# A change to a kernel

A Trainium2 kernel in Tile for eight cores. Each change is traced through the code before it is run; then its result is given, and at the end why.

## The inputs

From the reference program:

~~~python
kernel_name = 'mk_xattn_seq_d1_seqx_r4_890192'
~~~

The reference program's inputs, by name, type and shape, before any split over the cores:

~~~text
x: bfloat16 [4, 1024, 256]
ctx_768: bfloat16 [4, 64, 192]
L0_xattn_Wq1: bfloat16 [256, 1024]
L0_xattn_Wk1: bfloat16 [256, 1024]
L0_xattn_Wv1: bfloat16 [256, 1024]
L0_xattn_Wo1: bfloat16 [1024, 256]
L0_xattn_bo1: bfloat16 [256]
L0_xattn_Wq2: bfloat16 [256, 1024]
L0_xattn_Wk2: bfloat16 [192, 1024]
L0_xattn_Wv2: bfloat16 [192, 1024]
L0_xattn_Wo2: bfloat16 [1024, 256]
L0_xattn_bo2: bfloat16 [256]
L0_xattn_Wp: bfloat16 [256, 2048]
L0_xattn_bp: bfloat16 [2048]
L0_xattn_W2: bfloat16 [1024, 256]
L0_xattn_b2: bfloat16 [256]
L0_xattn_g1: bfloat16 [256]
L0_xattn_be1: bfloat16 [256]
L0_xattn_g2: bfloat16 [256]
L0_xattn_be2: bfloat16 [256]
L0_xattn_g3: bfloat16 [256]
L0_xattn_be3: bfloat16 [256]
~~~

## The kernel

This version passes the check below. Parts that the changes do not touch are left out, as marked.

~~~python
import re
from contextlib import contextmanager
import concourse.bass as bass
import concourse.tile as tile
from concourse import mybir
from concourse.libnrt import PhysicalAddress, get_dma_mask_from_physical
from concourse.masks import make_identity
from concourse.kernels.custom_comms.operand import DstId, remote_transfer
BF = mybir.dt.bfloat16
F32 = mybir.dt.float32
ALU = mybir.AluOpType
ACTF = mybir.ActivationFunctionType
POOL = mybir.EngineType.Pool
PRE = "L0_xattn_"
D = 256
HEADS = 16
HP = HEADS // 2
CTXD = 192
NKEY2 = 64
FF = 1024
TOK = 512
EPS = 1e-5
SCALE = 0.125
PIECES = [[0], [1], [2, 3], [4, 5, 6, 7]]
# ... lines 25 to 55 stand in the diff
def input_shard_spec():
    return {
        "x": (("core_a", "core_b"), "hbm", None),
        "ctx_768": (("core_a", "core_b"), None, None),
        PRE + "Wq2": (None, "hbm"),
        PRE + "Wk2": (None, "hbm"),
        PRE + "Wv2": (None, "hbm"),
        PRE + "Wo2": ("hbm", None),
    }
class Op:
    def __init__(self, chain, engs, deps, fn, alloc=None, free=None, kind=None, tiled=False):
        self.chain, self.engs, self.deps, self.fn = chain, engs, [d for d in deps if d], fn
        self.alloc, self.free, self.kind, self.tiled = alloc, free, kind, tiled
class Chain:
    def __init__(self, name, sink):
        self.name, self.sink, self.psum, self.tiles = name, sink, {}, {}
    def add(self, engs, deps=(), fn=None, **kw):
        op = Op(self.name, {engs[0]: engs[1]} if isinstance(engs, tuple) else engs, deps, fn, **kw)
        self.sink.append(op)
        return op
def PE(us):
    return ("PE", us)
def DVE(us):
    return ("DVE", us)
def ACT(us):
    return ("ACT", us)
def GP(us):
    return ("POOL", us)
def either(dve, act):
    return {"DVE": dve, "ACT": act}
WAIT = "WAIT"
# ... lines 87 to 90 left out
class Kernel:
    def __init__(self, tc, ins, outs):
        self.tc = tc
        self.nc = tc.nc
        self.w = {k[len(PRE):]: v for k, v in ins.items() if k.startswith(PRE)}
        self.x = ins["x"]
        self.ctx = ins["ctx_768"]
        self.out = outs[0]
    def load(self, eng, name, shape, src):
        t = self.cp.tile(shape, BF, name=name)
        eng.dma_start(out=t[:], in_=src)
        return t
    def loads(self):
        nc, w, cp = self.nc, self.w, self.cp
        sp, act = nc.sync, nc.scalar
        self.xt = cp.tile([128, 4, D], BF, name="xt")
# ... lines 107 to 112 stand in the diff
        self.Wk = cp.tile([128, 2, 1024], BF, name="Wk")
        self.Wq = cp.tile([128, 2, 1024], BF, name="Wq")
        self.Wv = cp.tile([128, 2, 1024], BF, name="Wv")
        self.lnp = {}
        def col(eng, nm, n):
            t = cp.tile([128, n], BF, name="c_" + nm)
            eng.dma_start(out=t[:], in_=w[nm].rearrange("(k p) -> p k", p=128))
            if nm[0] == "g" or nm[:2] == "be":
                f = cp.tile([128, n], F32, name="f_" + nm)
                (nc.scalar.copy if nm[-1] == "1" else nc.gpsimd.tensor_copy)(f[:], t[:])
                t = f
            self.lnp[nm] = t
        def row(eng, nm):
            t = cp.tile([128, D], BF, name="r_" + nm)
            eng.dma_start(out=t[:], in_=w[nm][:].partition_broadcast(128))
            self.lnp[nm] = t
        sp.dma_start(out=self.Wk[:, :, 0:256], in_=wk[:, :, 0:256])
        act.dma_start(out=self.Wq[:, :, 0:256], in_=wq[:, :, 0:256])
        col(act, "g1", 2)
        col(act, "be1", 2)
        sp.dma_start(out=self.Wv[:, :, 0:256], in_=wv[:, :, 0:256])
# ... lines 134 to 139 stand in the diff
        t = self.cp.tile(shape, BF, name=name)
        v = t[0:1, 0, 0:1] if len(shape) == 3 else t[0:1, 0:1]
        self.nc.gpsimd.tensor_copy(v, gate)
        return t
# ... lines 144 to 159 stand in the diff
        nc, w = self.nc, self.w
        sp = nc.sync
        def big(nm, k, n):
            t = self.gated(nm, [128, k, n], gate)
            sp.dma_start(out=t[:], in_=w[nm].rearrange("(k p) n -> p k n", p=128))
            return t
        self.Wo1 = big("Wo1", 8, D)
        self.row(sp, "bo2")
        self.col(sp, "g2", 2)
        self.col(sp, "be2", 2)
        self.col(sp, "g3", 2)
        self.col(sp, "be3", 2)
        self.col(sp, "bp", 16)
        sp.dma_start(out=self.bpr[0:4], in_=w["bp"].rearrange("(g l p) -> l g p", l=4, p=128))
        self.row(sp, "b2")
        self.Wp = big("Wp", 2, 2048)
        self.W2 = big("W2", 8, D)
# ... lines 177 to 183 stand in the diff
        return pool.tile(shape, dt, name=tag, tag=tag, bufs=1)
    def evac(self, dst, src):
        (self.nc.scalar.copy if self.on == "ACT" else self.nc.vector.tensor_copy)(dst, src)
    def ln_stats(self, src, tag):
        nc, wp = self.nc, self.wp
        n = len(src)
        st = wp.tile([128, 2, 6], F32, name=f"st_{tag}", bufs=1)
        mv = wp.tile([128, 2, 2], F32, name=f"mv_{tag}", bufs=1)
        ve = wp.tile([128, 2], F32, name=f"ve_{tag}", bufs=1)
        rs = wp.tile([128, 2], F32, name=f"rs_{tag}", bufs=1)
        for i in range(n):
            nc.vector.bn_stats(st[:, i, :], src[i])
# ... lines 196 to 203 left out
    def ln_norm(self, lst):
        src, mv, rs, _, tag = lst
        xns = []
        for i, x in enumerate(src):
            xn = self.wp.tile([128, D], BF, name=f"xn_{tag}", bufs=2)
# ... lines 209 to 211 left out
    def ln_T(self, xns, gname, bname, dst, dcol):
        nc = self.nc
        n = len(xns)
        for i0 in range(0, n, 2):
            m = min(2, n - i0)
            pt = self.ps([128, 2, m, 128], BF)
            for i in range(m):
                for kt in range(2):
                    nc.tensor.transpose(pt[:, kt, i, :], xns[i0 + i][:, kt * 128:(kt + 1) * 128], self.ident[:])
            for kt in range(2):
                d, v = dst[:, kt, dcol + i0 * 128:dcol + (i0 + m) * 128], pt[:, kt].rearrange("p i t -> p (i t)")
                gc, bc = self.lnp[gname][:, kt:kt + 1], self.lnp[bname][:, kt:kt + 1]
                if kt and self.wide:
# ... lines 225 to 227 left out
    def proj_ops(self, pi):
        nc = self.nc
        hps = PIECES[pi]
        n = len(hps)
        Ko, Vo = self.K[pi][0], self.V[pi][0]
        ch = Chain(f"proj{pi}", self.ops)
        add, P = ch.add, ch.psum
        def mm(W, hp, key):
            c = slice(hp * 128, (hp + 1) * 128)
            P[key] = p = self.ps([128, TOK])
            for kt in range(2):
                nc.tensor.matmul(p[:], W[:, kt, c], self.hT[:, kt, :], start=(kt == 0), stop=(kt == 1))
        def one(W, dst, hp, key):
            m = add(PE(0.53), [], lambda: mm(W, hp, key), alloc=key)
            return add(either(0.62, 0.48), [m], lambda: self.evac(dst, P[key][:]), free=key)
        def q():
            for hp in hps:
                self.have["Q", hp] = one(self.Wq, self.QT[:, hp, :], hp, f"q{hp}")
        if pi == 0:
            q()
        done = []
        for k, hp in enumerate(hps):
            e = one(self.Wk, Ko[:, k, :], hp, f"k{hp}")
            self.have["K", hp, 0] = e
            done.append(e)
        per = 4 // n
        c = slice(hps[0] * 128, (hps[-1] + 1) * 128)
        def mv(it):
            P["v"] = p = self.ps([128, 512])
            for j in range(per):
                for kt in range(2):
                    nc.tensor.matmul(p[:, j * n * 128:(j + 1) * n * 128],
                                     self.hT[:, kt, (it + j) * 128:(it + j + 1) * 128], self.Wv[:, kt, c],
                                     start=(kt == 0), stop=(kt == 1))
            P["v", it] = p
        def ev(it):
            self.evac(
# ... lines 265 to 267 left out
        for it in range(0, 4, per):
            m = add(PE(0.53), [], lambda it=it: mv(it), alloc=f"v{it}")
            vs.append(add(either(0.62, 0.48), [m], lambda it=it: ev(it), free=f"v{it}"))
        vdone = vs[-1] if len(vs) == 1 else add((WAIT, 0.0), vs)
        snd = add(GP(0.5), done + vs, lambda: self.send_piece(pi))
        arr = self.have["arr", pi] = add((WAIT, 2.6 if pi < 3 else 4.0), [snd])
        for hp in hps:
            self.have["K", hp, 1] = arr
            self.have["V", hp, 0] = vdone
            self.have["V", hp, 1] = arr
        if pi:
            q()
    def send_piece(self, pi):
        self.send_pair(self.cc.sems[pi], (self.K[pi], self.V[pi]), 2)
    def send_pair(self, sem, parts, split):
        tc, cc = self.tc, self.cc
        for arm in tc.SwitchCoreId([POOL], n=128):
            me = arm.pa.phys
            pa = PhysicalAddress.from_phys(me ^ 1)
            mask = get_dma_mask_from_physical(me, me ^ 1)
            engs = [e for e in range(16) if mask >> e & 1]
            assert len(engs) == 16
            tr = []
            for i, (s, d) in enumerate(parts):
                s, d = flat(s), flat(d)
                eng = engs[i::split]
                tr.append(remote_transfer(
                    dst_ids=[DstId(rid=pa.rid, pnc=pa.pnc)],
                    dma_engine_mask=sum(1 << e for e in eng),
                    remote_sem=sem.sem, src=s, dst=d))
            cc.remote_dma_fused(tr)
        cc.wait_inc(sem, 16, acquire=[d[:] for _, d in parts])
    def qk(self, st):
        hp, c0, nit, t = st["hp"], st["c0"], st["nit"], st["t"]
        nc = self.nc
        pi = next(i for i, p in enumerate(PIECES) if hp in p)
        k = PIECES[pi].index(hp)
# ... lines 305 to 307 left out
        q0 = c0 * 128
        S = st["S"] = self.pS.tile([128, 2, 512], F32, name=st["tag"], tag=st["tag"], bufs=1)
        for l in range(per):
            half, jj = divmod(t * per + l, 4)
            Kp = self.K[pi][half]
            for h in range(2):
                nc.tensor.matmul(
                    S[:, h, l * W:(l + 1) * W],
                    Kp[h * 64:(h + 1) * 64, k, jj * 128:(jj + 1) * 128],
                    self.QT[h * 64:(h + 1) * 64, hp, q0:q0 + W], start=True, stop=True)
    def exp(self, st):
        P = st["P"] = self.wp.tile([128, 2, 512], BF, name="P", bufs=4)
        self.nc.scalar.activation(P[:], st["S"][:], ACTF.Exp, scale=SCALE)
    def av(self, st):
        t, k, nit = st["t"], st["k"], st["nit"]
        nc = self.nc
        P = st["P"]
# ... lines 325 to 328 left out
        O = self.O
        for l in range(per):
            half, jj = divmod(t * per + l, 4)
            Vp = self.V[st["pi"]][half]
# ... lines 333 to 343 left out
    def attention_ops(self):
        nc, wp = self.nc, self.wp
        ch = Chain("att", self.ops)
        add, have = ch.add, self.have
        steps = []
        for ci, (c0, nit) in enumerate(CHUNKS):
            for hp in range(8):
                for t in range(2 * nit):
                    n = len(steps)
                    steps.append(dict(hp=hp, ci=ci, c0=c0, nit=nit, t=t, u=n % 4, un=n // 4, tag=f"S{n % 2}",
# ... lines 354 to 357 left out
        for n, st in enumerate(steps):
            hp, ci, un = st["hp"], st["ci"], st["un"]
            half = st["t"] // st["nit"]
            qs.append(add(PE(0.27), [have["Q", hp], have["K", hp, half], back(qs, 1), back(es, 2)],
                          lambda st=st: self.qk(st), alloc=("S", n), tiled=True))
            es.append(add(ACT(0.9), [qs[-1], back(es, 1), back(avs, 4)], lambda st=st: self.exp(st),
                          free=("S", n), kind="exp"))
            avs.append(add(PE(0.27), [es[-1], have["V", hp, half], back(avs, 1)], lambda st=st: self.av(st),
                           alloc=("O", un) if st["u"] == 0 else None, tiled=True))
# ... lines 367 to 378 left out
            def norm(U=U):
                U["on"] = wp.tile([128, 4, 64], BF, name="on", bufs=4)
                (nc.vector if self.on == "DVE" else nc.gpsimd).tensor_tensor(
                    U["on"][:], U["Os"][:, :, 0:64], U["rl"].unsqueeze(2).to_broadcast([128, 4, 64]), op=ALU.mult)
            def turn(U=U):
                U["pt"] = self.ps([128, 2, 128], BF)
                for i in range(2):
                    nc.tensor.transpose(U["pt"][:, i, :],
                                        U["on"][:, 2 * i:2 * i + 2, :].rearrange("p h e -> p (h e)"), self.ident[:])
            def put(U=U, st=st, hp=hp, ci=ci):
                if ci not in oT:
                    oT[ci] = wp.tile([128, 8, 256], BF, name="oT", bufs=3)
                pt = U["pt"]
                if st["nit"] == 2:
                    self.evac(oT[ci][:, hp, :], pt[:].rearrange("p i t -> p (i t)"))
                else:
                    self.evac(oT[ci][:, hp - 1:hp + 1, 0:128], pt[:])
            u0s.append(add(DVE(0.34), [avs[-1], back(u3s, 3)], lambda j=join: j(0), free=("O0", un)))
            u1 = add(DVE(0.34), [u0s[-1]], lambda j=join: j(1), free=("O1", un))
            u2 = add(DVE(0.1), [u1], recip)
            u3s.append(add({"DVE": 0.34, "POOL": 0.6}, [u2, back(ts, 4)], norm))
            ts.append(add(PE(0.14), [u3s[-1]], turn, alloc=("T", un)))
            e = add(either(0.2, 0.3), [ts[-1]], put, free=("T", un))
            for h in ([hp] if st["nit"] == 2 else [hp - 1, hp]):
# ... lines 403 to 426 stand in the diff
                c = slice(hp * 128, (hp + 1) * 128)
                nc.tensor.matmul(p[:, hp, :], self.Wk2[:, 0, c], ctxT[:, 0, :], start=True, stop=False)
                nc.tensor.matmul(p[:, hp, :], self.Wk2[:, 1, c], ctxT[:, 1, :], start=False, stop=True)
# ... lines 430 to 436 stand in the diff
            nc.tensor.matmul(p[:], ctxTT[:, 1, :], self.Wv2[:, 1, :], start=False, stop=True)
        def ev():
            pv = P["v"][:].rearrange("p (k h e) -> p k h e", h=2, e=64)
# ... lines 440 to 469 stand in the diff
        have["Wo1"], have["Wp"], have["W2"] = (add((WAIT, us), [gate]) for us in (3.5, 6.5, 8.0))
    def c_ops(self, ti, oT, oi, direct, safe=False):
        nc, wp = self.nc, self.wp
        oc = slice(oi * 128, (oi + 1) * 128)
        ch = Chain(f"c{ti}", self.ops)
        add, P = ch.add, ch.psum
        have = {} if safe else self.have
        Wo1, Wp, W2, cross = (have.get(k) for k in ("Wo1", "Wp", "W2", "cross"))
        def tile(nm, shape, dt=BF, tag=None):
            tag = f"{tag or nm}_{ti}"
            if tag not in ch.tiles or ch.tiles[tag][0] != nm:
                ch.tiles[tag] = nm, wp.tile(shape, dt, name=tag, tag=tag, bufs=1)
            return ch.tiles[tag][1]
        def norm(x, extra, dep):
            src = {}
            def stats():
                src["l"] = self.ln_stats([x()], ti)
            def scale():
                src["x"] = self.ln_norm(src["l"])
            s0 = add(DVE(0.8), [dep], stats)
            s1 = add(GP(0.5), [s0], lambda: self.ln_pow(src["l"]))
            s2 = add(DVE(0.33), [s1], scale)
            more = add(GP(0.62), [s2], lambda: nc.gpsimd.tensor_tensor(x(), x(), self.lnp[extra][:], op=ALU.add))
            return src, s2, more
        def turn(src, gname, bname, hT, dep, lb):
            def mm():
                P["t"] = self.ps([128, 2, 128], BF)
                for kt in range(2):
                    nc.tensor.transpose(P["t"][:, kt, :], src["x"][0][:, kt * 128:(kt + 1) * 128], self.ident[:])
            def ev(kt):
                gc, bc = self.lnp[gname][:, kt:kt + 1], self.lnp[bname][:, kt:kt + 1]
                if self.on == "ACT":
                    nc.scalar.activation(hT()[:, kt, :], P["t"][:, kt, :], ACTF.Identity, bias=bc, scale=gc)
                else:
                    nc.vector.tensor_scalar(hT()[:, kt, :], P["t"][:, kt, :], gc, bc, ALU.mult, ALU.add)
            t = add(PE(0.14), [dep], mm, alloc=lb)
            return [add(either(0.26, 0.35), [t], lambda: ev(0), free=lb),
                    add(either(0.26, 0.35), [t], lambda: ev(1), free=lb)]
        def x2():
            return tile("x2", [128, D], F32)[:]
        def x3():
            return tile("x3", [128, D], F32)[:]
        def wo1(lo, hi):
            if lo == 0:
                P["a"] = self.ps([128, D])
            for hp in range(lo, hi):
                nc.tensor.matmul(P["a"][:], oT()[:, hp, oc], self.Wo1[:, hp, :], start=(hp == 0), stop=(hp == 7))
        heads = [have.get(("oT", ti, hp)) for hp in range(8)]
        if ti == 3:
            a1 = add(PE(0.8), heads[:6] + [Wo1], lambda: wo1(0, 6), alloc="a1")
            a1 = add(PE(0.27), [a1] + heads[6:], lambda: wo1(6, 8))
        else:
            a1 = add(PE(1.07), heads + [Wo1], lambda: wo1(0, 8), alloc="a1")
        a2 = add(DVE(0.35), [a1, have.get(("xb", ti))],
                 lambda: nc.vector.tensor_tensor(x2(), P["a"][:], self.xb[:, ti, :], op=ALU.add), free="a1")
# ... lines 525 to 528 left out
        def P2():
            return tile("P2", [128, 8, 128], tag="PG")
        def s2(t):
            P[t] = p = self.ps([128, 4, 128])
            for l in range(4):
                for kt in range(2):
                    nc.tensor.matmul(p[:, l, :], self.A[t][:, kt, l * 128:(l + 1) * 128], h2T()[:, kt, :],
                                     start=(kt == 0), stop=(kt == 1))
        def ex(t):
            nc.scalar.activation(P2()[:, t * 4:(t + 1) * 4, :], P[t][:], ACTF.Exp, scale=SCALE)
        if safe:
            e = [add(PE(1), hs, lambda: self.cross_safe(h2T(), P2()))] * 2
        else:
            e = []
            for t in range(2):
                m = add(PE(0.53), hs + [cross], lambda t=t: s2(t), alloc=t)
                e.append(add(ACT(0.48), [m], lambda t=t: ex(t), free=t, kind="exp"))
        def o2():
            return tile("o2", [128, 8, 2, 64])
        def av2(h0, n):
            P[h0 + 8] = p = self.ps([128, 2 * n, 65])
            for j in range(n):
                nc.tensor.matmul(p[:, 2 * j:2 * j + 2, :], P2()[:, h0 + j, :], self.V2[(h0 + j) // 4][:, (h0 + j) % 4],
                                 start=True, stop=True)
        def nrm(h0, n):
            p = P[h0 + 8]
            o = 64 + ti * 16 + 2 * h0
# ... lines 556 to 560 left out
        for h0, n in ((0, 3), (3, 3), (6, 2)):
            m = add(PE(0.2), e[:1] if h0 == 0 else e, lambda h0=h0, n=n: av2(h0, n), alloc=h0 + 8)
            os.append(add(DVE(0.6), [m], lambda h0=h0, n=n: nrm(h0, n), free=h0 + 8))
# ... lines 564 to 566 left out
        def to2():
            P["o"] = pt = self.ps([128, 8, 128], BF)
            for hp in range(8):
                nc.tensor.transpose(pt[:, hp, :], o2()[:, hp].rearrange("p h e -> p (h e)"), self.ident[:])
        def eo2(g):
            s = slice(g * 4, (g + 1) * 4)
            self.evac(o2T()[:, s], P["o"][:, s])
        m = add(PE(0.53), os, to2, alloc="o")
        eo = [add(either(0.34, 0.48), [m], lambda: eo2(0), free="o"),
              add(either(0.34, 0.48), [m], lambda: eo2(1), free="o")]
        def wo2():
            P["a"] = self.ps([128, D])
            for hp in range(8):
                nc.tensor.matmul(P["a"][:], o2T()[:, hp, :], self.Wo2[hp // 4][:, hp % 4, :], start=(hp == 0), stop=(hp == 7))
        m = add(PE(1.07), eo, wo2, alloc="a2")
        dep = add(DVE(0.35), [m, more], lambda: nc.vector.tensor_tensor(x3(), P["a"][:], x2(), op=ALU.add), free="a2")
# ... lines 583 to 590 left out
        def ff(f, biased=False):
            P[f + 20] = p = self.ps([128, 4, 128])
# ... lines 593 to 595 left out
            for l in range(4):
                for kt in range(2):
                    nc.tensor.matmul(p[:, l, :], self.Wp[:, kt, (f + l) * 128:(f + l + 1) * 128], h3T()[:, kt, :],
                                     start=(kt == 0 and not biased), stop=(kt == 1 and (l == 3 or not biased)))
        def gate(t):
# ... lines 601 to 607 left out
        def w2(t):
            if t == 0:
                P["a"] = self.ps([128, D])
            for kt in range(t * 4, t * 4 + 4):
                nc.tensor.matmul(P["a"][:], u()[:, kt, :], self.W2[:, kt, :], start=(kt == 0), stop=(kt == 7))
        def yo():
            P["y"] = tile("y", [128, D])
            nc.vector.tensor_tensor(P["y"][:], P["a"][:], x3(), op=ALU.add)
        us = []
        if direct:
            gs = []
            for t in range(2):
                m = add(PE(0.8), hs + [Wp], lambda t=t: ff(8 + t * 4, True), alloc=28 + 4 * t)
                gs.append(add(ACT(0.48), [m], lambda t=t: gate(t), free=28 + 4 * t, kind="gelu"))
            for t in range(2):
                m = add(PE(0.8), hs + [Wp], lambda t=t: ff(t * 4, True), alloc=20 + 4 * t)
                us.append(add(DVE(0.62), [m, gs[t]], lambda t=t: glu(t), free=20 + 4 * t))
        else:
            ms = []
            for dst, f0 in ((gl, 8), (u, 0)):
                for t in range(2):
                    f = f0 + t * 4
                    m = add(PE(0.53), hs + [Wp], lambda f=f: ff(f), alloc=f + 20)
                    ms.append(add(DVE(0.62), [m], lambda dst=dst, t=t, f=f: bias(dst, t, f), free=f + 20))
            g = add(ACT(0.95), ms, lambda: nc.scalar.activation(gl()[:], gl()[:], ACTF.Gelu), kind="gelu")
            us = [add(DVE(0.62), [g], lambda: nc.vector.tensor_tensor(u()[:], gl()[:], u()[:], op=ALU.mult))] * 2
        m0 = add(PE(0.53), [us[0], W2], lambda: w2(0), alloc="a3")
        m1 = add(PE(0.53), [m0, us[1]], lambda: w2(1))
        y = add(DVE(0.35), [m1, more], yo, free="a3", kind="y")
        add(GP(0.3), [y], lambda: (self.gather_safe if safe else self.gather)(ti, P["y"]))
# ... lines 638 to 648 stand in the diff
        T = {}
        def compare():
            T["t"] = t = wp.tile([128, 128], F32, name="ok0", bufs=1)
            T["ok"] = ok = wp.tile([128, 128], F32, name="ok1", bufs=1)
            nc.gpsimd.tensor_scalar(t[:], self.rl[:], SAFE_LO, None, ALU.is_ge)
            nc.gpsimd.tensor_scalar(ok[:], self.rl[:], SAFE_HI, None, ALU.is_le)
            nc.gpsimd.tensor_tensor(ok[:], ok[:], t[:], op=ALU.mult)
        def lowest():
            T["low"] = wp.tile([128, 1], F32, name="okm", bufs=1)
            nc.vector.tensor_reduce(T["low"][:], T["ok"][:], axis=mybir.AxisListType.X, op=ALU.min)
        def send():
            fl = wp.tile([128, 2], BF, name="okf", bufs=1)
            nc.gpsimd.tensor_scalar(fl[:], T["low"][:].to_broadcast([128, 2]), -1.0, 1.0, ALU.mult, ALU.add)
            sem = cc.sems[len(PIECES) + 4]
            inc = cc.remote_dma_broadcast_einops(self.flags[:], fl[:], remote_sem=sem, repeat="R p f -> S p R f")
            cc.wait_inc(sem, inc, acquire=[self.flags[:]])
        c = add(GP(0.9), self.cross_done, compare)
        add(GP(0.4), [add(DVE(0.2), [c], lowest)], send)
    def unsafe(self):
        nc, cp = self.nc, self.cp
        m = cp.tile([1, 1], F32, name="flm")
        i = cp.tile([1, 1], mybir.dt.int32, name="fli")
# ... lines 671 to 674 left out
    def cross_safe(self, h2T, P2):
        nc, wp = self.nc, self.wp
        S = self.pS.tile([128, 2, 512], F32, name="S", tag="S", bufs=2)
        for g in range(2):
            for kt in range(2):
                nc.tensor.matmul(S[:, g, :], h2T[:, kt, :], self.A[g][:, kt, :],
                                 start=(kt == 0), stop=(kt == 1))
        Sv = S[:].rearrange("p g (h k) -> p (g h) k", k=64)
# ... lines 683 to 688 left out
        pt = self.ps([128, 8, 128], BF)
        for hp in range(8):
            nc.tensor.transpose(pt[:, hp, :], Pt[:, hp * 128:(hp + 1) * 128], self.ident[:])
        nc.vector.tensor_copy(P2[:], pt[:])
    def gather_safe(self, ti, y):
        nc, cc = self.nc, self.cc
        g, sem = self.gsafe[ti], cc.sems[len(PIECES) + 5 + ti]
        inc = cc.remote_dma_broadcast_einops(g[:], y[:], remote_sem=sem, repeat="R p f -> S p R f")
        cc.wait_inc(sem, inc, acquire=[g[:]])
        ov = self.out.rearrange("b n d -> (b n) d").rearrange("(r t p) d -> p r t d", r=8, p=128)
        nc.sync.dma_start(out=ov[:, :, ti, :], in_=g[:])
    def redo(self):
        nc, wp = self.nc, self.wp
        self.wide = False
        for ti in range(4):
            oT = wp.tile([128, 8, 128], BF, name="oTs", bufs=1)
            for hp in range(8):
                pi = next(i for i, p in enumerate(PIECES) if hp in p)
                k = PIECES[pi].index(hp)
                on = wp.tile([128, 2, 64], BF, name="ons", bufs=2)
                for h in range(2):
                    r = slice(h * 64, (h + 1) * 64)
                    S = self.pS.tile([128, 2, 512], F32, name="S", tag="S", bufs=2)
                    for half in range(2):
                        nc.tensor.matmul(S[:, half, :], self.QT[r, hp, ti * 128:(ti + 1) * 128],
                                         self.K[pi][half][r, k, :], start=True, stop=True)
                    Sv = S[:].rearrange("p a b -> p (a b)")
# ... lines 716 to 720 left out
                    pt = self.ps([128, 8, 128], BF)
                    for j in range(8):
                        nc.tensor.transpose(pt[:, j, :], Pt[:, j * 128:(j + 1) * 128], self.ident[:])
                    PT = wp.tile([128, 8, 128], BF, name="PTs", bufs=2)
                    nc.vector.tensor_copy(PT[:], pt[:])
                    O = self.po.tile([128, 65], F32, name="O0", tag="O0", bufs=1)
                    for j in range(8):
                        nc.tensor.matmul(O[:], PT[:, j, :],
                                         self.V[pi][j // 4][:, j % 4, (k * 2 + h) * 65:(k * 2 + h + 1) * 65],
# ... lines 730 to 733 left out
                pt = self.ps([128, 128], BF)
                nc.tensor.transpose(pt[:], on[:].rearrange("p h e -> p (h e)"), self.ident[:])
                nc.vector.tensor_copy(oT[:, hp, :], pt[:])
            self.ops = []
            self.c_ops(ti, lambda: oT, 0, True, safe=True)
            for op in self.ops:
                self.on = next(iter(op.engs))
                op.fn()
    def order(self):
        left = {i for i, op in enumerate(self.ops) if WAIT not in op.engs}
        for i, eng, bank in re.findall(r"(\d+)([PVAG])(\d?)", ORDER):
            op = self.ops[int(i)]
            left.remove(int(i))
            self.on = {"P": "PE", "V": "DVE", "A": "ACT", "G": "POOL"}[eng]
            self.slot = ("O0", "O1", "S0", "S1", "g0", "g1")[int(bank)] if bank else None
# ... lines 749 to 751 left out
        self.slot = self.on = None
    def run(self):
        tc, nc = self.tc, self.nc
        with tc.sbuf_pool(name="const", bufs=1) as cp, tc.tile_pool(name="dr", bufs=1, space=bass.MemoryType.DRAM) as dp:
            self.cp = cp
            self.flags = cp.tile([128, 8, 2], BF, name="flags")
            self.gsafe = [dp.tile([128, 8, D], BF, name=f"gsafe{ti}") for ti in range(4)]
            self.ident = cp.tile([128, 128], BF, name="ident")
            self.mhalf = cp.tile([128, 4], F32, name="mhalf")
            self.ind = cp.tile([128, 4, 128], BF, name="ind")
            self.bpr = cp.tile([128, 4, 128], BF, name="bpr")
            self.rl = cp.tile([128, 128], F32, name="rl")
            self.hT = cp.tile([128, 2, TOK], BF, name="hT")
            self.QT = cp.tile([128, 8, TOK], BF, name="QT")
            self.xb = cp.tile([128, 4, D], F32, name="xb")
            self.A = [cp.tile([128, 2, 512], BF, name=f"A{o}") for o in "op"]
            self.K2b = cp.tile([128, 4, 128], BF, name="K2b")
            self.V2 = [cp.tile([128, 4, 2, 65], BF, name=f"Vx{o}") for o in "op"]
            self.Wo2 = [cp.tile([128, 4, D], BF, name=f"Wo2{o}") for o in "op"]
            self.ctxT = cp.tile([128, 2, 64], BF, name="ctxT")
            self.ctxTT = cp.tile([128, 2, 128], BF, name="ctxTT")
            self.K, self.V, self.gath = [], [], []
            for pi, hps in enumerate(PIECES):
                n = len(hps)
                self.K.append([cp.tile([128, n, TOK], BF, name=f"K{pi}{o}") for o in "op"])
                self.V.append([cp.tile([128, 4, n * 130], BF, name=f"V{pi}{o}") for o in "op"])
            for ti in range(4):
                self.gath.append(cp.tile([128, 8, D], BF, name=f"gath{ti}"))
            self.loads()
            warm = cp.tile([128, 512], BF, name="warm")
            nc.vector.memset(warm[:], 0.0)
            nc.vector.memset(self.mhalf[:], -0.5)
            make_identity(nc, self.ident[:])
            for pi, hps in enumerate(PIECES):
                nc.gpsimd.memset(
                    self.V[pi][0][:].rearrange("p j (h e) -> p j h e", e=65)[:, :, :, 64:65], 1.0)
            nc.gpsimd.memset(self.K2b[:], 0.0)
            nc.gpsimd.memset(self.V2[0][:], 0.0)
            for h in range(2):
                nc.gpsimd.memset(self.V2[0][h * 64:(h + 1) * 64, :, h, 64:65], 1.0)
            nc.gpsimd.memset(self.bpr[:], 0.0)
            nc.gpsimd.tensor_copy(self.ind[:], self.ident[:, 0:4].unsqueeze(2).to_broadcast([128, 4, 128]))
# ... lines 794 to 800 stand in the diff
                                                     mybir.EngineType.DVE}):
                        self.emit(warm)
                with tc.If(self.unsafe(), preferred_fallthrough_block=False):
                    with self.pools("r"):
                        self.redo()
    @contextmanager
    def pools(self, tag):
        tc = self.tc
        with (
            tc.sbuf_pool(name="work" + tag, bufs=2) as self.wp,
            tc.psum_pool(name="pS" + tag, bufs=2) as self.pS,
            tc.psum_pool(name="pO" + tag, bufs=1) as self.po,
            tc.psum_pool(name="pG" + tag, bufs=2) as self.pg,
        ):
            yield
    def emit(self, warm):
        nc, wp = self.nc, self.wp
        self.wide = True
        self.slot = self.on = None
        self.gn = 0
        self.cross_done, self.have = [], {}
        pw = self.po.tile([128, 512], F32, name="O0", tag="O0", bufs=1)
        for _ in range(WARM):
            nc.tensor.matmul(pw[:], warm[:, 0:128], warm[:], start=True, stop=True)
        lst = []
# ... lines 826 to 831 stand in the diff
        for _ in range(2):
            nc.tensor.matmul(pw[:], warm[:, 0:128], warm[:], start=True, stop=True)
        self.ops = []
        self.proj_ops(0)
        k = 0
        for op in self.ops:
            if op.fn:
                if len(op.engs) > 1:
                    self.on = "ACT" if k % 2 == 0 else "DVE"
                    k += 1
                op.fn()
        self.wide = False
        self.ops = []
        self.have["arr", 0] = arr = Chain("proj0", self.ops).add((WAIT, 3.2))
        self.have["K", 0, 1] = self.have["V", 0, 1] = arr
        add = Chain("xb", self.ops).add
        for i in range(4):
            self.have["xb", i] = add(GP(0.62), [], lambda i=i: nc.gpsimd.tensor_tensor(
                self.xb[:, i, :], self.xt[:, i, :], self.lnp["bo1"][:], op=ALU.add))
        for pi in range(1, len(PIECES)):
            self.proj_ops(pi)
        oT = self.attention_ops()
        self.cross_ops()
        for ci, (c0, nit) in enumerate(CHUNKS):
            for i in range(nit):
                self.c_ops(c0 + i, lambda ci=ci: oT[ci], i, ci > 0)
        self.flag_ops()
        self.order()
def kernel(tc, ins, outs):
    Kernel(tc, ins, outs).run()
~~~

## The check

Each version is built for the chip and then run in the instruction-level simulator with its race detector on. The run must end, and the outputs must be finite and agree with the reference within bounds. A version can fail by a data race, a semaphore race, a deadlock, NaN or inf, wrong values, a read of memory that it has not written, or a refusal by the build. The simulator fills memory that was never written with NaN and refuses most reads of bytes that still belong to an earlier tile. Tile gives a tile its slot at its first write; tiles of one tag take their slots in the order in which the code first writes them, while other ready work may be reordered; a deadlock over slots is found when the kernel is built.

## Change 1, to the kernel above

~~~diff
--- before.py
+++ after.py
@@ -25,31 +25,31 @@
 CHUNKS = [(0, 2), (2, 1), (3, 1)]
 WARM = 12
 ORDER = """
-1G 7P4 38P5 4G 8A 55P 3G 39A 58P 2G 11P4 56A 15P5 12A 57P 5P4 16A 19P5 59A 6V 61P 20A 60P 64P 9G 62A 26P4
-24P5 65A 27V 73P 63P 25A 66P 76P 67V 74A 17P4 68V 18A 69V 13P5 70V 75P 79P 14A 34P4 22G 36P5 77A 80A 35V 78P
-82P 37V 30P4 42P5 83A 31V 91P 43A 94P 81P 84P 32P4 92A 85V 343G 40P5 86V 33A 87V 97P 88V 93P 95A 49P4 41V
-28P5 98A 50V 100P 109P 29A 96P 99P 45G 47P4 101A 345P5 112P 110A 48V 102P 115P 346V 352P4 103V 113A 348P5
-104V 347G 353V 118P 116A 111P 105V 127P 349V 114P 117P 119A 106G 71P4 107P5 72V 130P 108V 128A 120P 133P
-360G 121V 51P4 131A 122V 356P5 123V 136P 134A 52V 129P 124G 132P 137A 145P 357V 135P 125P4 89P5 126V 138P
-90V 146A 148P 139V 151P 354P4 140V 141V 149A 350P5 355V 147P 142G 154P 152A 150P 351V 163P 153P 358G 155A
-143P4 144V 53P5 164A 166P 156P 54V 169P 157V 167A 158V 159V 172P 165P 160V 170A 168P 181P 171P 173A 161P4
-162V 184P 174P 182A 175V 187P 176V 185A 177V 190P 178V 183P 188A 186P 179P5 180V 199P 191A 189P 192P 202P
-200A 193V 205P 194V 195V 203A 201P 196V 208P 204P 206A 197P4 198V 217P 364P5 209A 218A 409P4 365V 366V 220P
-223P 410V 207P 367G 210P 221A 411V 226P 368V 412G 211V 224A 370P5 212V 235P 227A 369G 372V 371V 219P 213V
-222P 413V 238P 225P 214V 228P 236A 414G 373P4 229V 375P5 239A 230V 231V 374A 241P 232V 244P 376A 237P 240P
-379P4 242A 377P5 243P 380V 253P 245A 381P4 378V 246P 256P 254A 382V 215P5 383P4 247V 216V 233P5 248V 257A
-385V 259P 384A 234V 255P 249V 262P 250V 386P5 260A 251P4 263A 387V 271P 252A 274P 258P 261P 388V 264P 272A
-415P5 389G 265V 277P 275A 416V 266V 278A 280P 390V 267V 273P 417V 276P 392P4 268V 391G 418P5 394V 281A 393V
-279P 289P 419A 292P 282P 420P4 283V 290A 397P5 284V 285V 293A 291P 398V 295P 421A 286G 298P 426P4 424P5 296A
-294P 427V 297P 307P 425V 299A 401P4 269P5 308A 402V 310P 270A 300P 313P 301V 422P5 395P4 311A 302V 423V 316P
-396V 309P 314A 312P 315P 303V 325P 317A 304V 428P5 305P4 326A 430V 318P 429V 306A 328P 331P 319V 431P4 320V
-329A 321V 322V 454P5 432V 332A 323P4 433V 334P 324V 327P 455V 330P 434G 333P 456V 399P2 335A 287P4 435V 400V
-336P 457G 288A 437P5 337V 436G 438A 439V 497P3 338V 458V 444P4 339V 446P2 445V 442P0 459G 447V 440P5 340G
-403A 341P1 460P4 443V 342A 441V 461A 498P 462A 404V 463P2 499V 448A 405P0 500V 406P 449V 465P1 501G 407V
-464A 502V 450P5 408G 467P4 466A 504P3 451P 503G 468V 506A 469P0 505A 471P2 452V 453G 507P1 472V 509P4 508A
-470V 511P3 510A 473P5 513P2 512V 515P1 475V 474A 516V 514V 476P0 477V 517P4 541G 478V 518A 542V 519A 479G
-543G 480V 520P3 482P5 481G 521V 484A 483V 522V 485P1 523G 489P2 524V 487P0 526P4 525G 486A 527V 528A 491P3
-488A 490V 533P5 492V 535P1 529P4 531P0 530A 493P2 534V 532A 494P 536V 537P3 495V 538P 496G 539V 540G
+11P4 3G 17P5 4G 12A 55P 1G 18A 58P 15P4 2G 56A 24P5 345G 16A 57P 61P 25A 7P4 5P5 59A 62A 8V 60P 64P 6V 26P4
+9G 13P5 65A 27V 63P 14A 66P 73P 67V 76P 19P4 68V 69V 74A 42P5 20A 70V 75P 79P 77A 43V 22G 40P4 28P5 80A 41V
+82P 29A 91P 78P 81P 36P4 83A 34P5 92A 37V 94P 35A 97P 343G 84P 30P4 85V 95A 38P5 86V 31A 87V 100P 88V 93P
+98A 96P 39V 32P4 47P5 101A 33V 109P 112P 48A 99P 45G 102P 49P4 110A 103V 71P5 104V 115P 105V 113A 106V 111P
+116A 114P 50V 118P 72V 117P 127P 119A 51P4 89P5 128A 52V 130P 90A 133P 120P 53P5 354G 131A 121V 107P4 122V
+136P 123V 134A 54V 129P 137A 145P 124G 108V 132P 135P 148P 138P 146A 125P5 139V 151P 126V 140V 149A 350P4
+141V 147P 142V 152A 154P 150P 351V 163P 153P 155A 143P5 348P4 144V 166P 164A 156P 349V 169P 157V 167A 158V
+346P5 159V 172P 160V 165P 170A 168P 171P 347V 181P 173A 161P4 352G 162V 174P 184P 182A 175V 187P 176V 177V
+185A 183P 178V 186P 190P 188A 179P5 180V 199P 189P 191A 202P 192P 200A 193V 205P 194V 203A 195V 201P 196V
+208P 204P 206A 197P4 198V 217P 207P 209A 358P5 218A 210P 359V 220P 360V 223P 221A 211V 403P4 361G 212V 362V
+226P 224A 404V 219P 235P 213V 222P 363G 405V 227A 225P 238P 214G 228P 236A 215P5 406G 364P4 229V 230V 239A
+241P 216V 231V 237P 242A 232V 244P 240P 407V 233P5 365V 245A 234V 253P 366V 243P 408G 409P5 369P4 410V 254A
+411V 256P 259P 370A 246P 247V 257A 412P5 248V 414P4 249V 260A 262P 250V 255P 413A 271P 416P5 415A 258P 261P
+417V 263A 420P4 418P5 264P 421V 272A 274P 419V 277P 251P4 265V 266V 275A 422P5 278A 424V 280P 252V 273P 423V
+276P 267V 289P 279P 268V 281A 425P4 290A 269P5 426V 282P 270A 292P 283V 295P 284V 448P4 285V 293A 286V 287P5
+296A 427V 291P 288A 298P 449V 307P 428G 294P 297P 450V 299A 429V 367P5 300P 451G 308A 310P 452V 313P 430G
+368A 301V 454P4 375P5 453G 302V 311A 303V 456V 309P 314A 304V 316P 312P 455V 315P 376V 325P 317A 457P4 459P5
+326A 328P 458A 318P 460A 331P 319V 465P4 461P5 320V 329A 321V 327P 466V 334P 322G 332A 330P 323P4 462V 463P2
+305P5 324V 335A 333P 464V 306A 336P 491P4 337V 338V 467P3 339V 373P5 340V 431P2 341P0 468V 469A 371P1 374V
+342A 432A 372V 470P3 433A 492P 471V 377P0 493V 494V 440P5 379A 438P2 378A 436P1 472V 495G 380P3 496V 473G
+439V 498P4 497G 474V 500A 434P0 499V 476P2 381V 475G 382V 478A 503P4 477A 501P3 504A 441V 502A 383G 481P2
+505P4 437V 509P5 483P3 506V 384V 507P1 485P4 482A 510V 385G 386P2 508V 486V 387A 479P5 388A 535G 511P1 435V
+480A 512V 393P4 513A 484V 389P2 536V 514P0 442A 537G 390V 443V 487P5 515V 488P 516V 391P1 489V 444P3 517G
+445P 392V 490G 518V 395P2 520P0 446V 522V 519G 521A 447G 396V 529P5 394V 525P1 397A 523P3 526A 398V 524A
+527P0 530V 399P2 528V 400P 401V 531P4 402G 532P 533V 534G
 """
 SAFE_LO, SAFE_HI = 1e-15, 1e15
 GROUP = [list(range(8))]
@@ -107,6 +107,18 @@
         xs = self.x.rearrange("o (t p) d -> p (o t) d", p=128)
         sp.dma_start(out=self.xt[:, 0:2], in_=xs[:, 0:2])
         act.dma_start(out=self.xt[:, 2:4], in_=xs[:, 2:4])
+        self.ctxt = cp.tile([64, CTXD], BF, name="ctxt")
+        act.dma_start(out=self.ctxt[:], in_=self.ctx.rearrange("o k d -> (o k) d"))
+        self.Wk2 = cp.tile([128, 2, 512], BF, name="Wk2")
+        self.Wv2 = cp.tile([128, 2, 512], BF, name="Wv2")
+        for t in (self.Wk2, self.Wv2):
+            nc.gpsimd.memset(t[64:128, 1, :], 0.0)
+        def tall(t, nm):
+            sp.dma_start(out=t[:, 0, :], in_=w[nm][0:128, :])
+            sp.dma_start(out=t[0:64, 1, :], in_=w[nm][128:192, :])
+        tall(self.Wk2, "Wk2")
+        self.Wq2 = cp.tile([128, 2, 512], BF, name="Wq2")
+        act.dma_start(out=self.Wq2[:], in_=w["Wq2"].rearrange("(k p) n -> p k n", p=128))
         wk = w["Wk1"].rearrange("(k p) n -> p k n", p=128)
         wq = w["Wq1"].rearrange("(k p) n -> p k n", p=128)
         wv = w["Wv1"].rearrange("(k p) n -> p k n", p=128)
@@ -134,6 +146,7 @@
         sp.dma_start(out=self.Wk[:, :, 256:1024], in_=wk[:, :, 256:1024])
         sp.dma_start(out=self.Wv[:, :, 256:1024], in_=wv[:, :, 256:1024])
         sp.dma_start(out=self.Wq[:, :, 256:1024], in_=wq[:, :, 256:1024])
+        tall(self.Wv2, "Wv2")
         row(sp, "bo1")
         self.col, self.row = col, row
     def gated(self, name, shape, gate):
@@ -144,16 +157,6 @@
     def loads_1(self, gate):
         nc, w = self.nc, self.w
         sp = nc.sync
-        self.ctxt = self.gated("ctxt", [64, CTXD], gate)
-        sp.dma_start(out=self.ctxt[:], in_=self.ctx.rearrange("o k d -> (o k) d"))
-        self.Wk2 = self.gated("Wk2", [128, 2, 512], gate)
-        self.Wv2 = self.gated("Wv2", [128, 2, 512], gate)
-        for t, s in ((self.Wk2, w["Wk2"]), (self.Wv2, w["Wv2"])):
-            nc.gpsimd.memset(t[64:128, 1, :], 0.0)
-            sp.dma_start(out=t[:, 0, :], in_=s[0:128, :])
-            sp.dma_start(out=t[0:64, 1, :], in_=s[128:192, :])
-        self.Wq2 = self.gated("Wq2", [128, 2, 512], gate)
-        sp.dma_start(out=self.Wq2[:], in_=w["Wq2"].rearrange("(k p) n -> p k n", p=128))
         nc.gpsimd.tensor_copy(self.Wo2[0][0:1, 0, 0:1], gate)
         sp.dma_start(out=self.Wo2[0][:], in_=w["Wo2"].rearrange("(k p) n -> p k n", p=128))
     def loads_2(self, gate):
@@ -177,7 +180,7 @@
     def ps(self, shape, dt=F32):
         tag = self.slot
         if tag is None:
-            tags = ("g0", "S0", "O0", "g1", "S1", "O1") if self.wide else ("g0", "g1")
+            tags = ("g0", "S0", "g1", "S1", "O1") if self.wide else ("g0", "g1")
             tag = tags[self.gn % len(tags)]
             self.gn += 1
         pool = {"S": self.pS, "O": self.po, "g": self.pg}[tag[0]]
@@ -403,24 +406,16 @@
                 for i in range(st["nit"]):
                     self.have["oT", st["c0"] + i, h] = e
         return oT
-    def cross_ops(self):
+    def cross_start(self):
         nc, cp = self.nc, self.cp
-        ctxT, ctxTT = self.ctxT, self.ctxTT
-        ch = Chain("cross", self.ops)
-        add, P, have = ch.add, ch.psum, self.have
-        gate = add(GP(1.5), [have["arr", 2]], lambda: self.loads_1(self.V[2][1][0:1, 0, 0:1]))
-        here = add((WAIT, 3.5), [gate])
+        ctxT, P = self.ctxT, {}
         def t0():
             P["c"] = p = self.ps([128, 2, 64], BF)
             nc.tensor.transpose(p[:, 0, :], self.ctxt[:, 0:128], self.ident[0:64, 0:64])
             nc.tensor.transpose(p[0:64, 1, :], self.ctxt[:, 128:192], self.ident[0:64, 0:64])
         def e0():
-            nc.vector.tensor_copy(ctxT[:, 0, :], P["c"][:, 0, :])
-            nc.vector.tensor_copy(ctxT[0:64, 1, :], P["c"][0:64, 1, :])
-        def twice():
-            for h in range(2):
-                nc.gpsimd.tensor_copy(ctxTT[:, 0, h * 64:(h + 1) * 64], ctxT[:, 0, :])
-                nc.gpsimd.tensor_copy(ctxTT[0:64, 1, h * 64:(h + 1) * 64], ctxT[0:64, 1, :])
+            nc.scalar.copy(ctxT[:, 0, :], P["c"][:, 0, :])
+            nc.scalar.copy(ctxT[0:64, 1, :], P["c"][0:64, 1, :])
         def k2():
             P["k"] = p = self.ps([128, 4, 64])
             for hp in range(4):
@@ -430,7 +425,31 @@
         def ek():
             for h in range(2):
                 r = slice(h * 64, (h + 1) * 64)
-                nc.vector.tensor_copy(self.K2b[r, :, h * 64:(h + 1) * 64], P["k"][r, :, :])
+                nc.scalar.copy(self.K2b[r, :, h * 64:(h + 1) * 64], P["k"][r, :, :])
+        self.Wq2T = cp.tile([128, 4, D], BF, name="Wq2T")
+        def wt():
+            P["w"] = p = self.ps([128, 4, D], BF)
+            for hp in range(4):
+                for kt in range(2):
+                    nc.tensor.transpose(p[:, hp, kt * 128:(kt + 1) * 128],
+                                        self.Wq2[:, kt, hp * 128:(hp + 1) * 128], self.ident[:])
+        t0()
+        e0()
+        k2()
+        ek()
+        wt()
+        nc.scalar.copy(self.Wq2T[:], P["w"][:])
+    def cross_ops(self):
+        nc, cp = self.nc, self.cp
+        ctxT, ctxTT = self.ctxT, self.ctxTT
+        ch = Chain("cross", self.ops)
+        add, P, have = ch.add, ch.psum, self.have
+        gate = add(GP(1.5), [have["arr", 2]], lambda: self.loads_1(self.V[2][1][0:1, 0, 0:1]))
+        here = add((WAIT, 3.5), [gate])
+        def twice():
+            for h in range(2):
+                nc.gpsimd.tensor_copy(ctxTT[:, 0, h * 64:(h + 1) * 64], ctxT[:, 0, :])
+                nc.gpsimd.tensor_copy(ctxTT[0:64, 1, h * 64:(h + 1) * 64], ctxT[0:64, 1, :])
         def v2():
             P["v"] = p = self.ps([128, 512])
             nc.tensor.matmul(p[:], ctxTT[:, 0, :], self.Wv2[:, 0, :], start=True, stop=False)
@@ -440,30 +459,19 @@
             for h in range(2):
                 r = slice(h * 64, (h + 1) * 64)
                 nc.vector.tensor_copy(self.V2[0][r, :, h, 0:64], pv[r, :, h, :])
-        Wq2T = cp.tile([128, 4, D], BF, name="Wq2T")
-        def wt():
-            P["w"] = p = self.ps([128, 4, D], BF)
-            for hp in range(4):
-                for kt in range(2):
-                    nc.tensor.transpose(p[:, hp, kt * 128:(kt + 1) * 128],
-                                        self.Wq2[:, kt, hp * 128:(hp + 1) * 128], self.ident[:])
         def a(kt):
             P["a", kt] = p = self.ps([128, 4, 128])
             for hp in range(4):
-                nc.tensor.matmul(p[:, hp, :], Wq2T[:, hp, kt * 128:(kt + 1) * 128], self.K2b[:, hp, :],
+                nc.tensor.matmul(p[:, hp, :], self.Wq2T[:, hp, kt * 128:(kt + 1) * 128], self.K2b[:, hp, :],
                                  start=True, stop=True)
-        c0 = add(DVE(0.35), [add(PE(0.14), [here], t0, alloc="c")], e0, free="c")
-        tw = add(GP(0.7), [c0], twice)
-        k0 = add(DVE(0.6), [add(PE(0.3), [c0], k2, alloc="k")], ek, free="k")
+        tw = add(GP(0.7), [], twice)
         v0 = add(DVE(0.7), [add(PE(0.53), [tw], v2, alloc="v")], ev, free="v")
-        w0 = add(either(0.66, 0.95), [add(PE(0.53), [here], wt, alloc="w")],
-                 lambda: self.evac(Wq2T[:], P["w"][:]), free="w")
         done = [v0]
         for kt in range(2):
-            m = add(PE(0.27), [w0, k0], lambda kt=kt: a(kt), alloc=f"a{kt}")
+            m = add(PE(0.27), [], lambda kt=kt: a(kt), alloc=f"a{kt}")
             done.append(add(either(0.62, 0.48), [m], lambda kt=kt: self.evac(
                 self.A[0][:, kt, :], P["a", kt][:].rearrange("p j k -> p (j k)")), free=f"a{kt}"))
-        snd = add(GP(0.5), done, lambda: self.send_pair(
+        snd = add(GP(0.5), done + [here], lambda: self.send_pair(
             self.cc.sems[len(PIECES) + 9], (self.A, self.V2, self.Wo2), 3))
         have["cross"] = add((WAIT, 3.6), [snd])
         gate = add(GP(1.3), [have["arr", 3]], lambda: self.loads_2(self.V[3][1][0:1, 0, 0:1]))
@@ -638,11 +646,12 @@
     def gather(self, ti, y):
         nc, cc = self.nc, self.cc
         g = self.gath[ti]
-        sem = cc.sems[len(PIECES) + ti]
-        inc = cc.remote_dma_broadcast_einops(g[:], y[:], remote_sem=sem, repeat="R p f -> S p R f")
-        cc.wait_inc(sem, inc, acquire=[g[:]])
         ov = self.out.rearrange("b n d -> (b n) d").rearrange("(r t p) d -> p r t d", r=8, p=128)
-        nc.sync.dma_start(out=ov[:, :, ti, :], in_=g[:])
+        parts = [(0, 128, len(PIECES) + ti)] if ti < 3 else [(0, 64, len(PIECES) + 3), (64, 128, len(PIECES) + 10)]
+        for lo, hi, k in parts:
+            inc = cc.remote_dma_broadcast_einops(g[lo:hi], y[lo:hi], remote_sem=cc.sems[k], repeat="R p f -> S p R f")
+            cc.wait_inc(cc.sems[k], inc, acquire=[g[lo:hi]])
+            nc.sync.dma_start(out=ov[lo:hi, :, ti, :], in_=g[lo:hi])
     def flag_ops(self):
         nc, wp, cc = self.nc, self.wp, self.cc
         add = Chain("flag", self.ops).add
@@ -794,7 +803,7 @@
             nc.gpsimd.memset(self.ctxT[64:128, 1, :], 0.0)
             nc.gpsimd.memset(self.ctxTT[64:128, 1, :], 0.0)
             outs = [t[1][:] for t in self.K + self.V + [self.A, self.V2, self.Wo2]] + [t[:] for t in self.gath + self.gsafe + [self.flags]]
-            with tc.collective(replica_groups=GROUP, sems=len(PIECES) + 10, shared_outs=outs) as cc:
+            with tc.collective(replica_groups=GROUP, sems=len(PIECES) + 11, shared_outs=outs) as cc:
                 self.cc = cc
                 with self.pools("m"):
                     with tc.manual_schedule(engines={mybir.EngineType.PE, mybir.EngineType.Activation, POOL,
@@ -826,6 +835,7 @@
         for a in range(2):
             lst.append(self.ln_stats([self.xt[:, 2 * a + i, :] for i in range(2)], f"in{a}"))
             self.ln_pow(lst[-1])
+        self.cross_start()
         xns = [self.ln_norm(v) for v in lst]
         for a in range(2):
             self.ln_T(xns[a], "g1", "be1", self.hT, 256 * a)
~~~

### Trace

1. The hunks in order.
 - `ORDER`: a new string over renumbered ops, with bank digits 0 to 5 (O0, O1, S0, S1, g0, g1).
 - `loads`: `ctxt`, `Wk2`, `Wv2`, `Wq2` become ungated const tiles; there are two Pool memsets, `tall` DMAs on SP, and `ctxt`/`Wq2` DMAs on ACT.
 - `loads_1`: only the `Wo2[0]` gate and load remain.
 - `ps`: O0 leaves the wide tags.
 - `cross_start`: `t0`, `e0`, `k2`, `ek`, `wt` and the `Wq2T` copy move to the prologue, with the evacuations on ACT.
 - `cross_ops`: six ops go; `tw` and `a` lose their deps; `here` moves to the send.
 - `gather`: tile 3 splits at partition 64, with sem index 14.
 - `sems`: +10 becomes +11.
 - `emit`: `cross_start()` is called between the statistics and `ln_norm`.

2. Numbering for `ORDER`. Op 0 is a WAIT and 1–4 are xb. proj1 is 5–12 (`snd` 9), proj2 13–27 (`snd` 22), proj3 28–54 (`snd` 45). Attention has 16 units of 18 ops from 55 to 342. Cross has gate 343, here 344, tw 345, v2/ev 346/347, a0 348/349, a1 350/351, snd 352, WAIT 353, gate 354, WAITs 355–357. c0 is 358–402, c1 403–447, c2 448–490, c3 491–534 (its a1 is two ops), flag 535–537. The string tops out at `537G`; the old one topped out at `543G`, and six ops were removed. Engine letters fit: 345G, 346P5, 347V, 352G, 354G, 535G, 536V.

3. Does any op precede its producer in the string?
 - First trips: 55P and 58P use piece 0. 73P (hp 1) follows 12A and 6V, and 79P (its remote half) follows 9G, which follows 8V and 6V. 91P follows 25A and 14A. 22G follows 14A, 16A, 18A, 20A. 45G follows 29A, 31V, 33V, 35A, 37V, 39V, 41V, 43V. 127P follows 48A and 29A.
 - Cross: `345G` comes long before `346P5`; `351V`, `349V`, `347V` all precede `352G`; `343G` is after `22G`; `354G` is after `45G`.
 - Output chains: 358P needs the eight chunk-0 puts, the last being 198V, which precedes it. 448P follows 270A. 491P needs 288A, 306A, 324V, all earlier; 492P follows 342A. 397A follows 390V, 392V, 394V, 396V. 442A follows 435V, 437V, 439V, 441V. 399P follows 398V. 377P follows 372V, 374V, 376V. Pool power steps precede their scalings: 361G/362V, 383G/384V, 495G/496V, 517G/518V. 535G follows 510V. No inversion appears.

4. Does an explicit bank get a new tile before the old one's evacuation in queue order? That could hold PE in a cycle, if the evacuation depends on PE work behind the new tile's write.
 - g0: 11P/12A, 15P/16A, 7P/8V, 26P/27V; middle 350P/351V, 348P/349V, 161P/162V; later 403P/404V, 364P/365V+366V, 369P/370A, 414P/415A, 420P/421V, 251P/252V; end 503P/504A, 505P/506V, 485P/486V, 393P/394V, 531P/533V. Each reader precedes the next writer.
 - g1: 17P/18A, 24P/25A, 5P/6V, 13P/14A; middle 125P/126V, 143P/144V, 346P/347V; end 509P/510V, 479P/480A, 487P/489V, 529P/530V. Ordered.
 - O0: 341P is after 337V, the last attention read of O0; 342A, then 377P/378A+379A, 434P/435V, 514P/515V, 520P/521A+522V, 527P. Ordered.
 - O1: 371P after 338V; 372V, 436P/437V, 507P/508V, 511P/512V+513A, 391P/392V, 525P. Ordered.
 - S0: the last exp reading it, 332A, precedes 463P; then 464V, 431P/432A+433A, 438P/439V, 476P/477A+478A, 481P/482A, 386P/387A+388A, 389P/390V, 395P/396V, 399P.
 - S1: 335A precedes 467P; 468V+469A, 470P/471V, 380P/381V, 501P/502A, 483P/484V, 444P/446V, 523P.
 Attention's own O tiles: 75P follows 67V and 68V; 201P follows 193V and 194V; 327P follows 319V and 320V. For the four `P` buffers, exp 131A (n=17) needs av n=13, 114P, which is earlier on PE. The slot question closes.

5. Prologue slots. `pw` takes O0, and two more `pw` matmuls are issued after both `ln_T` calls. The wide sequence is now t0 g0, k2 S0, wt g1, first `ln_T` S1, second O1, then piece 0 uses g0, S0, g1. With the former tag list the third call, `wt`, would have asked for O0 while PE still had `pw` matmuls behind it. The new list `("g0", "S0", "g1", "S1", "O1")` skips O0, so no wait runs backwards. Piece 0's g0 waits for `e0`, S0 for `ek`, g1 for the `Wq2T` copy; all three are earlier on ACT and depend only on earlier PE work and loads.

6. Bytes and legality in `cross_start`. `wt` is 4·256·2 = 2048 bytes, one bank; `k2` is 4·64·4 = 1024; `t0` is 256. S tags span two banks and g and O one each, so all fit. The ACT copies read bf16 and fp32 from PSUM into SBUF; the Trainium skill's PSUM page lets ScalarE read any dtype at element alignment. `e0` reads `[:, 0, :]` and `[0:64, 1, :]`, exactly what the two transposes write. The `k2` pairs run start then stop per hp, finishing one group before the next clears the bank's bits.

7. Could a matmul read unwritten bytes? `Wk2[64:128, 1, :]` and `Wv2[64:128, 1, :]` come from `nc.gpsimd.memset(t[64:128, 1, :], 0.0)`, and the rest from the two `tall` DMAs. `ctxT[64:128, 1]` and `ctxTT[64:128, 1]` are zeroed in `run` before `emit`, as is `K2b`, and `make_identity` precedes too. `ctxt` and all of `Wq2` have whole-tile loads. `ek` fills the diagonal blocks of the zeroed `K2b`. `a` reads `self.Wq2T`, set by `cross_start` before `cross_ops` runs. The missing deps on `tw` and `a` affect only list order; the producers stand earlier in program order and Tile adds the waits.

8. Removed gating: do the four tiles still need it? They are local and never destinations of a peer, so arrival is irrelevant. `Wo2[0]`, which is sent, keeps its gate; `here` remains before the send, and the send reads `Wo2[0]` after its tracked load. Const storage is moved in time, not grown, so no space sum is needed.

9. Semaphores: pieces 0–3, gathers 4–7, flag 8, safe gathers 9–12, cross 13, new 14. The count is 4+11 = 15, so index 14 is in range and not shared. Each half of tile 3 has its own sem, hence no increment can meet the other's wait.

10. Split gather: both operands are 64 partitions, `g[0:64]`/`y[0:64]` and `g[64:128]`/`y[64:128]`. Destinations are disjoint, and each output DMA reads only its acquired half. Together they cover `ov[:, :, 3, :]`. If Pool waits on the first half before issuing the second, all eight cores do so alike and every first half has already been issued, so there is no cycle. The builder's rule for 64-partition broadcasts is not printed; the increment is taken from the returned `inc`, not a constant.

11. Weighing: no fault was met. The riskiest new access is the early use of PSUM by `cross_start` around the live `pw` tile, closed by the removal of O0 from the wide tags. What remains open is the unseen broadcast builder for half-height operands, and the hidden lines around `norm` and `join`. The forecast is a pass.

Verdict before the run: it passes the check (chance of passing: 87 in 100).

### Result

The version passed the check.

## Why change 1 passed

A near version deadlocked:

~~~text
concourse.bass_interp.DeadlockException: Deadlock detected!
Tile O0_261 (needed by I-262, InstMatmult from kernel.py::434) is waiting for a slot of tag 'O0' (without tag= or offset=, a tile's tag is its name) of pool 'pOm' (bufs=1); all of that tag's slots are held by O0_211.
If the tiles on a line above must be live at the same time, raise bufs= for their tag or give some of them another tag.
Core 0, ins I-263, InstMatmult from kernel.py::434 deadlocked waiting for instruction I-262, InstMatmult from kernel.py::434 to start in instruction I-263
[cut]
~~~

From that version to this one:

~~~diff
--- before.py
+++ after.py
@@ -181,5 +181,5 @@
         tag = self.slot
         if tag is None:
-            tags = ("g0", "S0", "O0", "g1", "S1", "O1") if self.wide else ("g0", "g1")
+            tags = ("g0", "S0", "g1", "S1", "O1") if self.wide else ("g0", "g1")
             tag = tags[self.gn % len(tags)]
             self.gn += 1
~~~

The place most likely to break is PSUM tag `O0` in the prologue. `pw = self.po.tile([128, 512], F32, name="O0", tag="O0", bufs=1)` is written by the warm-up matmuls and again by the `for _ in range(2)` loop after both `ln_T` calls. `O0` is therefore not free while `cross_start` runs.

`cross_start` makes three `ps` calls. With `("g0", "S0", "O0", "g1", "S1", "O1")` the third, `wt`, draws `O0`. Its first transpose must wait for `pw` to be released, but the last `pw` matmuls stand later in the PE order, so neither can proceed.

The near version's message fits. `O0_261` waits for a slot "held by O0_211", and the location it names is the transpose in `wt`. `O0_211` is `pw`: the message gives no Python name, but `pw` is the only tile of tag `O0` that the code makes in this pool before `wt`.

The tag list without `O0` gives `wt` g1 and the two `ln_T` calls S1 and O1. Piece 0 then takes g0, S0 and g1, whose earlier readers precede on ACT. In the kernel before the change, only the two `ln_T` calls (g0, S0) came before the last `pw` matmuls, so `O0` came up after them.

The deciding rule, one slot per tag with `bufs=1`, comes from the code and the message. The near version gives no program, so nothing reaches a chip.

The trace in hindsight. The forecast was right. Step 5 decided it: it named `wt` as the third call, asking for `O0` "while PE still had `pw` matmuls behind it", which is the near version's deadlock. Two details are off, and nothing turns on them. Step 3 writes `31V` where the new string has `31A`, which still precedes `45G`. Step 5's "only" leaves out the Pool memset of `K2b`, which `ek` also follows and which stands earlier in `run`.

Step 4 checks a selection of the bank hand-overs; g0's 454P, 457P, 465P, 491P and 498P are among those not listed, and the pass settles the rest for the build. Step 10's "If Pool waits" is settled: by default `cc.wait_inc` holds no engine, and later accesses to the acquired buffers wait. Its open doubt about 64-partition broadcasts is settled for the build and simulator; a chip run is not run. The lines left out around `norm` and `join` hid no fault that the check meets.

To carry over. When tile allocations move into a prologue that cycles through PSUM tags, replay the tag sequence and check that no call lands on a `bufs=1` tag whose current tile is still written later in the same engine's order.
